# A change to a kernel

A Trainium2 kernel in Tile for eight cores. Each change is traced through the code before it is run; then its result is given, and at the end why.

## The inputs

From the reference program:

~~~python
kernel_name = 'mk_prb_d1_jaxref_r8_d39e0a'
~~~

The reference program's inputs, by name, type and shape, before any split over the cores:

~~~text
L0_attn_x: bfloat16 [4, 1024, 128]
L0_attn_w_qkv: bfloat16 [384, 128]
L0_attn_w_proj: bfloat16 [128, 128]
L0_attn_b_proj: bfloat16 [128]
L0_attn_rpe_q_table: bfloat16 [16, 8, 63]
L0_attn_rpe_k_table: bfloat16 [16, 8, 63]
L0_attn_rpe_v_table: bfloat16 [16, 63, 8]
L0_ffn_gate_w: bfloat16 [64, 128]
L0_ffn_gate_b: bfloat16 [64]
L0_ffn_w1: bfloat16 [64, 88, 128]
L0_ffn_w2: bfloat16 [64, 128, 88]
L0_ffn_w3: bfloat16 [64, 88, 128]
L0_ffn_ws1: bfloat16 [176, 128]
L0_ffn_ws2: bfloat16 [128, 176]
L0_ffn_ws3: bfloat16 [176, 128]
~~~

## The kernel

This version passes the check below. Parts that the changes do not touch are left out, as marked.

~~~python
import numpy as np
import concourse.bass as bass
import concourse.tile as tile
from concourse import mybir
BF = mybir.dt.bfloat16
F32 = mybir.dt.float32
I32 = mybir.dt.int32
U32 = mybir.dt.uint32
ACTF = mybir.ActivationFunctionType
ALU = mybir.AluOpType
AX = mybir.AxisListType
SCALE = 8 ** -0.5
EPS = 1e-5
GROUPS = [list(range(8))]
LOW, HIGH = 1e-28, 1e34
FULL = 2304
PR = 15
SAFE = 70.0 ** 2 / 3.0
def input_shard_spec():
    eight = ("core_a", "core_b", "hbm")
    return {
        "L0_ffn_w1": (eight, None, None),
        "L0_ffn_w2": (eight, None, None),
        "L0_ffn_w3": (eight, None, None),
    }
def units_of_bank(b):
    if b == 0:
        return [(J, J, 1, 128 * J, 0) for J in range(4)]
    if b == 1:
        return [(J, J - 1, 1, 128 * (J - 1), 0) for J in range(1, 5)]
    if b == 2:
        return [(0, 1, 1, 0, 1), (1, 2, 1, 128, 1), (2, 3, 1, 256, 1), (0, 3, 1, 384, 1)]
    if b == 3:
        return [(0, 2, 1, 0, 1), (1, 3, 1, 128, 1), (2, 0, 1, 256, 0), (3, 1, 1, 384, 0)]
    if b == 4:
        return [(3, 0, 1, 0, 0), (4, 0, 3, 128, 0)]
    return [(b, 0, 4, 0, 0)]
VIDX = {(0, J): J for J in range(8)}
VIDX.update({(1, J): 8 + J for J in range(3)})
def kernel(tc, ins, outs):
    nc = tc.nc
    V, S, G, T, Y = nc.vector, nc.scalar, nc.gpsimd, nc.tensor, nc.sync
    x = ins["L0_attn_x"][:].flatten_outer_dims()
    out = outs[0]
    pid = nc.partition_id()
    half = pid % 2
    def mm(o, l, r, start=False):
        T.matmul(o, lhsT=l, rhs=r, start=start, stop=True, skip_group_check=True)
    def view(t, offset, dims):
        a = t[:]
        return bass.AP(a.tensor, offset, [list(a.ap[0])] + [list(d) for d in dims])
    def flat(t):
        return t[:].rearrange("p a b -> p (a b)")
    with (
# ... lines 55 to 60 left out
        tc.tile_pool(name="dram", bufs=1, space=bass.MemoryType.DRAM) as D,
    ):
        def banks(*shapes):
            t = PS.tile([128, 2, 512], F32, name="bk", tag="s", bufs=3)
            res = []
            for k_, shape in enumerate(shapes):
                a = t[:shape[0], k_, 0:int(np.prod(shape[1:]))]
                res.append(a.rearrange("p (a b) -> p a b", a=shape[1]) if len(shape) == 3 else a)
            return res
        def bank(shape=(128, 512)):
            return banks(shape)[0]
        def single(name):
            return PM.tile([128, 512], F32, name=name, tag="m")
        xt = C.tile([128, 8, 128], BF, name="xt")
        Y.dma_start(out=xt[:, 0:4], in_=x[bass.ds(pid * 512, 512), :].rearrange("(p t) c -> p t c", t=4))
        S.dma_start(out=xt[:, 4:8], in_=x[bass.ds((pid // 2) * 1024 + (1 - half) * 512, 512), :].rearrange("(p t) c -> p t c", t=4))
        wqkv = C.tile([128, 3, 128], BF, name="wqkv")
        Y.dma_start(out=wqkv[:], in_=ins["L0_attn_w_qkv"][:, :].rearrange("(a p) c -> p a c", p=128))
        rk_in = C.tile([128, 63], BF, name="rk_in")
        S.dma_start(out=rk_in[:], in_=ins["L0_attn_rpe_k_table"][:, :, :].rearrange("h d m -> (h d) m"))
        rq_in = C.tile([128, 63], BF, name="rq_in")
        Y.dma_start(out=rq_in[:], in_=ins["L0_attn_rpe_q_table"][:, :, :].rearrange("h d m -> (h d) m"))
        rv_ap = ins["L0_attn_rpe_v_table"][:, :, :]
        rvn = C.tile([128, 2, 128], BF, name="rvn")
        for j in range(2):
            S.dma_start(out=rvn[:, j].rearrange("p (h d) -> p h d", d=8), in_=rv_ap[:, 62 * j, :][None].to_broadcast([128, 16, 8]))
        rv_in = C.tile([16, 63, 8], BF, name="rv_in")
        Y.dma_start(out=rv_in[:], in_=rv_ap)
        gw_in = C.tile([64, 128], BF, name="gw_in")
        Y.dma_start(out=gw_in[:], in_=ins["L0_ffn_gate_w"][:, :])
        gb = C.tile([128, 64], BF, name="gb")
        Y.dma_start(out=gb[:], in_=ins["L0_ffn_gate_b"][None, :].to_broadcast([128, 64]))
        wp_in = C.tile([128, 128], BF, name="wp_in")
        bp_in = C.tile([1, 128], BF, name="bp_in")
        ws1_in = C.tile([88, 2, 128], BF, name="ws1_in")
        ws3_in = C.tile([88, 2, 128], BF, name="ws3_in")
        ws2_in = C.tile([128, 176], BF, name="ws2_in")
        w1_in = C.tile([88, 8, 128], BF, name="w1_in")
        w3_in = C.tile([88, 8, 128], BF, name="w3_in")
        w2_in = C.tile([128, 8, 88], BF, name="w2_in")
        def late_loads():
            Y.dma_start(out=wp_in[:], in_=ins["L0_attn_w_proj"][:, :])
            Y.dma_start(out=bp_in[:], in_=ins["L0_attn_b_proj"][None, :])
            Y.dma_start(out=ws1_in[:], in_=ins["L0_ffn_ws1"][:, :].rearrange("(a p) c -> p a c", p=88))
            Y.dma_start(out=ws3_in[:], in_=ins["L0_ffn_ws3"][:, :].rearrange("(a p) c -> p a c", p=88))
            Y.dma_start(out=ws2_in[:], in_=ins["L0_ffn_ws2"][:, :])
            Y.dma_start(out=w1_in[:], in_=ins["L0_ffn_w1"][:, :, :].rearrange("e i c -> i e c"))
            Y.dma_start(out=w3_in[:], in_=ins["L0_ffn_w3"][:, :, :].rearrange("e i c -> i e c"))
            Y.dma_start(out=w2_in[:], in_=ins["L0_ffn_w2"][:, :, :].rearrange("e d i -> d e i"))
        def iota(shape, pattern, base, cm, name, dt=F32):
            t_ = C.tile(shape, dt, name=name)
            G.iota(t_[:], pattern, base=base, channel_multiplier=cm, allow_small_or_imprecise_dtypes=True)
            return t_
        def zero(t, eng=None):
            a = t[:]
            if len(a.shape) == 3:
                a = a.rearrange("p a b -> p (a b)")
            elif len(a.shape) == 4:
                a = a.rearrange("p a b c -> p (a b c)")
            (eng or G).memset(a.bitcast(U32), 0)
        mhalf = C.tile([128, 4], F32, name="mhalf")
        G.memset(mhalf[:], -0.5)
        warm = C.tile([128, 512], BF, name="warm")
        G.memset(warm[:].bitcast(U32), 0)
        def dummies(n):
            pw = single("pw")
            for _ in range(n):
                mm(pw[:], warm[:, 0:128], warm[:], start=True)
# ... lines 129 to 133 left out
        rtab = C.tile([128, 5, 32], F32, name="rtab")
# ... lines 135 to 141 left out
        vvs = C.tile([128, 11, 16, 32], BF, name="vv")
        ones2 = float(np.array([0x3F803F80], np.uint32).view(np.float32)[0])
        G.memset(vvs[:, 4:8].rearrange("p a b c -> p (a b c)").bitcast(F32), ones2)
        io16 = C.tile([128, 512], BF, name="io16", tag="sN")
        G.iota(io16[:], [[0, 32], [1, 16]], base=0, channel_multiplier=0, allow_small_or_imprecise_dtypes=True)
        tq_p = C.tile([128, 320], BF, name="tq_p")
        tk_p = C.tile([128, 288], BF, name="tk_p")
        zero(tq_p)
        zero(tk_p)
        G.memset(vvs[:, 0:4].rearrange("p a b c -> p (a b c)").bitcast(F32), ones2)
        G.memset(vvs[:, 8:11].rearrange("p a b c -> p (a b c)").bitcast(F32), ones2)
        kds = [C.tile([128, 4, 34, 32], BF, name=f"kd{i}") for i in range(2)]
        qds = [C.tile([128, 4, 512], BF, name=f"qd{i}") for i in range(2)]
        pv = PB.tile([16, 320, 8], BF, name="pv", tag="big", bufs=1)
        bts = [C.tile([128, 16, 32], BF, name=f"bt{i}") for i in range(2)]
        kA, qA, tqs, tks, tvs, E = {}, {}, {}, {}, {}, {}
        arr, wA = {}, {}
        ORDERED = {mybir.EngineType.PE, mybir.EngineType.DVE, mybir.EngineType.Activation, mybir.EngineType.SP, mybir.EngineType.Pool}
        with tc.manual_schedule(engines=ORDERED):
            for nm in ("k", "q"):
                arr[nm] = C.tile([128, 16, 32], BF, name="arr_" + nm, tag={"k": "sG", "q": "sH"}[nm])
                zero(arr[nm], V)
            onesr = C.tile([1, 128], BF, name="onesr")
            V.memset(onesr[:], 1.0)
            ones128 = C.tile([128, 1], BF, name="ones128")
            V.memset(ones128[:], 1.0)
            bad = C.tile([128, 4, 16], BF, name="bad")
            odd = C.tile([128, 2], F32, name="odd")
            V.tensor_copy(odd[:, 0:1], odd_tab[:, bass.ds(pid, 1)])
            natp = C.tile([128, 1], F32, name="natp")
# ... lines 172 to 175 left out
            pint = C.tile([128, 4], I32, name="pint")
            for j, (op_, val) in enumerate(((ALU.bitwise_and, 31), (ALU.arith_shift_right, 3), (ALU.bitwise_and, 7), (ALU.bitwise_and, 63))):
                V.tensor_scalar(pint[:, j:j + 1], iopi[:], val, None, op0=op_)
            perm = C.tile([128, 128], BF, name="perm")
            V.tensor_scalar(perm[:], iof[:], natp[:], None, op0=ALU.is_equal)
            pf = C.tile([128, 4], F32, name="pf")
            V.tensor_copy(pf[:], pint[:])
            r31, pdiv8, pmod8, pmod64 = (pf[:, j:j + 1] for j in range(4))
            ident = C.tile([128, 128], BF, name="ident")
            V.tensor_scalar(ident[:], iof[:], iop[:], None, op0=ALU.is_equal)
            hm = C.tile([128, 16], F32, name="hm")
            V.tensor_scalar(hm[:], iof[:, :16], pdiv8, None, op0=ALU.is_equal)
            V.tensor_scalar(arr["k"][:, :, 0:8], iof[:].rearrange("p (h d) -> p h d", d=8), iop[:], None, op0=ALU.is_equal)
            def rsqrt(va, n, name, fill=(), steps=3):
                fill = list(fill)
                def other():
                    if fill:
                        fill.pop(0)()
                yi = C.tile([128, n], I32, name=name + "_yi")
                V.tensor_scalar(yi[:], va.bitcast(I32), 1, None, op0=ALU.logical_shift_right)
                other()
                y = C.tile([128, n], F32, name=name + "_y")
# ... lines 198 to 204 left out
            def newton(y, va, n, name, other=lambda: None):
                t_ = C.tile([128, n], F32, name=name + "_t")
                V.scalar_tensor_tensor(t_[:], y[:], -0.5, y[:], op0=ALU.mult, op1=ALU.mult)
                other()
                V.tensor_tensor(t_[:], t_[:], va, op=ALU.mult)
                other()
                y2 = C.tile([128, n], F32, name=name + "_y")
                V.scalar_tensor_tensor(y2[:], t_[:], 1.5, y[:], op0=ALU.add, op1=ALU.mult)
                other()
                return y2
            def norm(src, n, name, fill=(), steps=3):
                st = C.tile([128, n, 6], F32, name=name + "_st")
                mv = C.tile([128, n, 2], F32, name=name + "_mv")
# ... lines 218 to 221 left out
                va = C.tile([128, n], F32, name=name + "_va")
                V.tensor_scalar(va[:], mv[:, :, 1], EPS, None, op0=ALU.add)
                if steps == 0:
                    rs = C.tile([128, n], F32, name=name + "_rs")
# ... lines 226 to 228 left out
            rk = C.tile([128, 63], F32, name="rk")
            rq = C.tile([128, 63], F32, name="rq")
            blend = {}
            def eff1(nm, src):
                blend[nm] = C.tile([128, 63], F32, name=nm + "_t")
                V.tensor_scalar(blend[nm][:], src[:], is_even, None, op0=ALU.mult)
            def eff2(nm, src, dst):
                V.scalar_tensor_tensor(dst[:], src[:, ::-1], is_odd, blend[nm][:], op0=ALU.mult, op1=ALU.add)
            def arow(nm, row, tab, m):
                V.tensor_scalar(arr[nm][:, :, row], hm[:], tab[:, m:m + 1], SCALE, op0=ALU.mult, op1=ALU.mult)
            oh32 = C.tile([128, 32], F32, name="oh32")
            rtmp = C.tile([128, 5, 32], F32, name="rtmp")
            rowi = C.tile([128, 5], F32, name="rowi")
# ... lines 242 to 246 left out
            V.tensor_scalar(oh32[:], iof[:, :32], r31, None, op0=ALU.is_equal)
            V.tensor_tensor(rtmp[:], rtab[:], oh32[:].unsqueeze(1).to_broadcast([128, 5, 32]), op=ALU.mult)
            V.tensor_reduce(rowi[:], rtmp[:], axis=AX.X, op=ALU.add)
            kon, qm0, qc0, qm1, qc1 = (rowi[:, j:j + 1] for j in range(5))
            dummies(9)
            wT = C.tile([128, 3, 128], BF, name="wT")
# ... lines 253 to 258 left out
            nmr = C.tile([128, 8], F32, name="nmr")
            V.scalar_tensor_tensor(nmr[:], mv[:, :, 0], -1.0, rs[:], op0=ALU.mult, op1=ALU.mult)
            xnb = C.tile([128, 1024], BF, name="xnb", tag="sA")
            for t in (4, 5, 6):
                S.activation(xnb[:, t * 128:t * 128 + 128], xt[:, t], ACTF.Identity, scale=rs[:, t:t + 1], bias=nmr[:, t:t + 1])
            for t in (7, 0, 1, 2, 3):
                V.tensor_scalar(xnb[:, t * 128:t * 128 + 128], xt[:, t], mv[:, t, 0:1], rs[:, t:t + 1], op0=ALU.subtract, op1=ALU.mult)
            def wslice(nm, g):
                return wA0[:, {"k": 0, "q": 1}[nm]] if g == 0 else wA[nm][:, g * 128 - 128:g * 128]
            def weights_qk():
                ps = banks((128, 384), (128, 384))
                for p_, (nm, i) in zip(ps, (("k", 1), ("q", 0))):
                    mm(p_, wqkv[:, i], flat(arr[nm])[:, 128:512], start=True)
                for p_, nm in zip(ps, ("k", "q")):
                    wA[nm] = C.tile([128, 384], BF, name="wA_" + nm)
                    S.copy(wA[nm][:], p_)
            xnT = C.tile([128, 1024], BF, name="xnT")
# ... lines 276 to 282 left out
            def project(g, hf):
                if hf:
                    kA[g] = PB.tile([128, 1024], BF, name="kA", bufs=2)
                    qA[g] = PB.tile([128, 2, 512], BF, name="qA", bufs=2)
                    pk, pq = bank(), single("pq")[:]
                else:
                    pk = bank()
                mm(pk, wslice("k", g), xnT[:, hf * 512:hf * 512 + 512], start=True)
                if hf:
                    mm(pq, wslice("q", g), xnT[:, 0:512], start=True)
                S.activation(kA[g][:, hf * 512:hf * 512 + 512], pk, ACTF.Identity, bias=kon)
                if hf:
                    V.tensor_scalar(qA[g][:, 0], pq, qm0, qc0, op0=ALU.mult, op1=ALU.add)
                    V.tensor_scalar(qA[g][:, 1, 128:512], pq[:, 128:512], qm1, qc1, op0=ALU.mult, op1=ALU.add)
        k8_d = D.tile([8, 16, 544], BF, name="k8_d")
        q8_d = D.tile([8, 16, 512], BF, name="q8_d")
        k8 = C.tile([128, 544], BF, name="k8", tag="sD")
        q8 = C.tile([128, 512], BF, name="q8", tag="sE")
        tq_d = D.tile([8, 16, 320], BF, name="tq_d")
        tk_d = D.tile([8, 16, 288], BF, name="tk_d")
        mask16 = C.tile([128, 512], BF, name="mask16")
        sel = C.tile([128, 32], BF, name="sel")
        def near_k():
            pa, pb = banks((128, 512), (128, 32))
            mm(pa, wT[:, 1], xnT[:, 0:512], start=True)
            mm(pb, wT[:, 1], xnT[:, 512:544], start=True)
            V.tensor_copy(k8[:, 0:512], pa)
            V.tensor_copy(k8[:, 512:544], pb)
            Y.dma_start(out=k8_d[:].rearrange("d h n -> h d n"), in_=k8[:, 0:544])
        def near_q():
            p_ = bank()
            mm(p_[:], wT[:, 0], xnT[:, 0:512], start=True)
            V.tensor_scalar(q8[:], p_[:], SCALE, None, op0=ALU.mult)
            Y.dma_start(out=q8_d[:].rearrange("d h n -> h d n"), in_=q8[:])
        with tc.manual_schedule(engines=ORDERED):
# ... lines 318 to 320 left out
            wA0 = C.tile([128, 2, 128], BF, name="wA0")
            S.copy(wA0[:], pA[:])
            dummies(1)
            project(0, 1)
            near_k()
            near_q()
            zero(kds[0])
            G.memset(pv[:].rearrange("h u d -> h (u d)").bitcast(U32), 0)
            rs = newton(rs, va[:], 8, "ln2")
            for t in range(4):
                E["xn32", t] = C.tile([128, 128], F32, name=f"xn32_{t}", tag=f"sx{t}")
                G.tensor_scalar(E["xn32", t][:], xt[:, t], mv[:, t, 0:1], rs[:, t:t + 1], op0=ALU.subtract, op1=ALU.mult)
        def near_tables():
            V.tensor_scalar(tk_p[:, 127:188], rq[:, 1:62], rq[:, 0:1], SCALE, op0=ALU.subtract, op1=ALU.mult)
            V.tensor_scalar(tk_p[:, 188:286], rq[:, 62:63].to_broadcast([128, 98]), rq[:, 0:1], SCALE, op0=ALU.subtract, op1=ALU.mult)
            V.tensor_scalar(tk_p[:, 0:30], rq[:, 32:62], rq[:, 62:63], SCALE, op0=ALU.subtract, op1=ALU.mult)
            Y.dma_start(out=tk_d[:].rearrange("d h u -> h d u"), in_=tk_p[:])
            V.tensor_scalar(tq_p[:, 97:158], rk[:, 1:62], rk[:, 62:63], None, op0=ALU.subtract)
            V.tensor_scalar(tq_p[:, 0:97], rk[:, 0:1].to_broadcast([128, 97]), rk[:, 62:63], None, op0=ALU.subtract)
            V.tensor_scalar(tq_p[:, 287:317], rk[:, 1:31], rk[:, 0:1], None, op0=ALU.subtract)
            Y.dma_start(out=tq_d[:].rearrange("d h u -> h d u"), in_=tq_p[:])
            l15 = C.tile([128, 1], F32, name="l15")
# ... lines 343 to 345 left out
        def expand(g, masks=True):
            krep = PB.tile([128, 4, 544], BF, name="krep", bufs=1)
            qrep = PB.tile([128, 4, 512], BF, name="qrep", bufs=1)
            tqs[g] = PB.tile([128, 4, 320], BF, name="tqx", bufs=2)
            tks[g] = PB.tile([128, 4, 288], BF, name="tkx", bufs=2)
            for dst, d_, n, step in ((krep, k8_d, 544, 0), (qrep, q8_d, 512, 0), (tks[g], tk_d, 288, 1), (tqs[g], tq_d, 320, 1)):
                a = d_[:]
                m = 4 * n - 16 * step
                src = bass.AP(a.tensor, a.offset + 4 * g * n, [[step, 16], [16 * n, 8], [1, m]])
                Y.dma_start(out=flat(dst)[:, 0:m], in_=src)
            E["krep", g], E["qrep", g] = krep, qrep
        def mask_k(g):
            kd, krep = kds[g % 2], E["krep", g]
            V.tensor_tensor(kd[:, :, :, 0:16], krep[:].rearrange("p h (b l) -> p h b l", l=16), mask16[:, 0:16].unsqueeze(1).unsqueeze(1).to_broadcast([128, 4, 34, 16]), op=ALU.mult)
        def mask_q(g):
            qd, qrep = qds[g % 2], E["qrep", g]
            V.tensor_tensor(qd[:], qrep[:], mask16[:].unsqueeze(1).to_broadcast([128, 4, 512]), op=ALU.mult)
        rvt = C.tile([128, 2, 128], F32, name="rvt", tag="sI")
        rvrow = C.tile([128, 2, 128], F32, name="rvrow", tag="sJ")
        def value_rows():
            V.tensor_scalar(rvt[:], rvn[:, ::-1], is_even, None, op0=ALU.mult)
            V.scalar_tensor_tensor(rvrow[:], rvn[:], is_odd, rvt[:], op0=ALU.mult, op1=ALU.add)
        def values(side, J0, n):
            p_ = single("pvr")[:].rearrange("p (a b) -> p a b", a=4)
            for k_ in range(n):
                J = J0 + k_
                mm(p_[:, k_], xnT[:, J * 128:J * 128 + 128], wT[:, 2], start=(k_ == 0))
            i = VIDX[(side, J0)]
            V.tensor_tensor(vvs[:, i:i + n, :, 0:8], p_[:, 0:n].rearrange("p n (h d) -> p n h d", d=8), rvrow[:, side].rearrange("p (h d) -> p h d", d=8).unsqueeze(1).to_broadcast([128, n, 16, 8]), op=ALU.add)
        pv_d = D.tile([16, 320, 8], BF, name="pv_d")
        def value_tables():
            rv_t = C.tile([16, 63, 8], F32, name="rv_t", tag="sL")
            V.tensor_scalar(rv_t[:], rv_in[:], is_even[:16], None, op0=ALU.mult)
            rv = C.tile([16, 63, 8], F32, name="rv", tag="sM")
            V.scalar_tensor_tensor(rv[:], rv_in[:, ::-1, :], is_odd[:16], rv_t[:], op0=ALU.mult, op1=ALU.add)
            G.tensor_tensor(pv[:, 97:158], rv[:, 1:62], rv[:, 62:63].to_broadcast([16, 61, 8]), op=ALU.subtract)
            G.tensor_tensor(pv[:, 0:97], rv[:, 0:1].to_broadcast([16, 97, 8]), rv[:, 62:63].to_broadcast([16, 97, 8]), op=ALU.subtract)
            G.tensor_tensor(pv[:, 287:317], rv[:, 1:31], rv[:, 0:1].to_broadcast([16, 30, 8]), op=ALU.subtract)
            Y.dma_start(out=pv_d[:], in_=pv[:])
            for i in range(2):
                zero(bts[i])
            zero(kds[1])
        def load_tv(g):
            a = pv_d[:]
            tvs[g] = PB.tile([128, 4, 190, 8], BF, name="tvx", bufs=2)
            src = bass.AP(a.tensor, a.offset + 4 * g * 320 * 8, [[8, 128], [320 * 8, 4], [1, 190 * 8]])
            Y.dma_start(out=tvs[g][:].rearrange("p h u d -> p h (u d)"), in_=src)
        pidf = C.tile([128, 1], F32, name="pidf")
        ident32 = C.tile([128, 128], F32, name="ident32")
        upper = C.tile([128, 128], BF, name="upper")
        asel = C.tile([128, 4, 128], BF, name="asel")
        def late_constants():
            V.tensor_copy(pidf[:], pid_tab[:, bass.ds(pid, 1)])
            V.tensor_scalar(ident32[:], iof[:], iop[:], None, op0=ALU.is_equal)
            V.tensor_scalar(upper[:], iof[:], iop[:], None, op0=ALU.is_ge)
        def proj_constants():
            zero(asel, V)
            V.tensor_scalar(asel[:].rearrange("p g (h r) -> p (g h) r", r=32)[:, :, 0:8], iof[:].rearrange("p (h d) -> p h d", d=8), iop[:], None, op0=ALU.is_equal)
        def token_numbers():
            E["u32t"] = u32t = C.tile([128, 32], F32, name="u32t")
            G.tensor_scalar(u32t[:], iof[:, :32], r31, None, op0=ALU.is_ge)
            E["slot_e"] = iota([128, 2, 128], [[2, 2], [1, 2], [0, 64]], 0, 0, "slot_e")
            E["e_of"] = iota([128, 4], [[2, 4]], 0, 0, "e_of")
            E["iob"] = iob = C.tile([128, 512], BF, name="iob", tag="sN")
            G.iota(iob[:], [[1, 512]], base=-256, channel_multiplier=0, allow_small_or_imprecise_dtypes=True)
        wpP = C.tile([128, 4, 128], BF, name="wpP")
        oT = [C.tile([128, 2, 512], BF, name=f"oT{g}") for g in range(4)]
        def scores(items, ps):
            uns = [units_of_bank(b) for b, h in items]
            for n in range(4):
                for k_, (b, h) in enumerate(items):
                    if n < len(uns[k_]):
                        J, it, nit, col, side = uns[k_][n]
                        g, r = h // 4, 32 * (h % 4)
                        mm(ps[k_][:, col:col + 128 * nit], kA[g][r:r + 32, J * 128:J * 128 + 128], qA[g][r:r + 32, side, it * 128:(it + nit) * 128], start=(n == 0))
        def op(grp, n, o, l, r, start=False):
            return (grp, max(n, 60), lambda: mm(o, l, r, start=start))
        def near_ops(b, h, ps, full):
            if b > 2:
                return []
            kd, tk, tq = kds[(h // 4) % 2], tks[h // 4], tqs[h // 4]
            hh = h % 4
            p4 = ps.rearrange("p (j c) -> p j c", c=128)
            qh = qds[(h // 4) % 2][:, hh].rearrange("p (t c l) -> p t c l", c=8, l=16)
            ops = []
            def kb(grp, col, n, jb, sec, c):
                if full:
                    return
                blk = view(kd, (hh * 34 + jb) * 32 + 16 * sec, [[1, 32]])
                ops.append(op(grp, n, ps[32 * grp:32 * grp + 32, col:col + n], blk, tk[:, hh, c:c + n]))
            def qb(cb, c, t0, nt):
                if full:
                    mm(p4[:, 0:nt, 16 * cb:16 * cb + 16], tq[:, hh, c:c + 128], qh[:, t0:t0 + nt, cb, :])
# ... lines 439 to 458 left out
        def value_ops(b, h, pr, av, started):
            ops = []
            r = 32 * (h % 4)
            for J, it, nit, col, side in units_of_bank(b):
                ops.append(op(h % 4, 128 * nit, av[r:r + 32, it * 128:(it + nit) * 128], vvs[:, VIDX[(side, J)], h, :], pr[:, col:col + 128 * nit], start=(h not in started)))
                started.add(h)
            return ops
        def table_ops(h, P, te):
            t4 = te[:].rearrange("p (t c) -> p t c", c=128)
            P0, P1, P2 = (p_.rearrange("p (j c) -> p j c", c=128) for p_ in P)
            def part(cb, lo, t0, nt, src, first=False):
                l = tvs[h // 4][:, h % 4, lo:lo + 16, :].rearrange("p u d -> p (u d)")
                mm(t4[:, t0:t0 + nt, 16 * cb:16 * cb + 16], l, src[:, 0:nt, 16 * cb:16 * cb + 16], start=first)
            for cb in range(8):
                part(cb, 112 - 16 * cb, 0, 4, P0, cb == 0)
            for cb in (6, 7):
                part(cb, 240 - 16 * cb, 0, 4, P1)
            for cb in (0, 1):
                part(cb, 174 - 16 * cb, 1, 3, P2)
# ... lines 478 to 490 left out
        flag = C.tile([1, 1], F32, name="flag")
        flagi = C.tile([1, 1], I32, name="flagi")
        def finish_group(g, av, check):
            at = W.tile([128, 512], F32, name="at", tag="at", bufs=1)
            V.transpose(at[:], av[:])
            a3 = at[:].rearrange("p (n r) -> p n r", r=32)
            rec = W.tile([128, 16], F32, name="rec", bufs=2)
            V.reciprocal(rec[:], a3[:, :, 8])
            if check:
                inside = W.tile([128, 16], F32, name="inside", bufs=2)
# ... lines 501 to 506 left out
        def count_bad():
            pb = bank((1, 64))
            mm(pb, ones128[:], bad[:].rearrange("p g n -> p (g n)"), start=True)
            V.tensor_reduce(flag[:], pb, axis=AX.X, op=ALU.add)
            V.tensor_copy(flagi[:], flag[:])
        def attend(groups, items, hooks):
# ... lines 513 to 517 left out
            while len(done_groups) < len(groups) or step <= max(hooks, default=0):
# ... lines 519 to 521 left out
                if quad:
                    pair = [PS.tile([128, 2, 512], F32, name="s", tag="s", bufs=3) for _ in range(2)]
                    scores(quad, [pair[k_ // 2][:, k_ % 2] for k_ in range(4)])
                    cols += 512
                    prs = [PB.tile([128, 2, 512], BF, name="pr", bufs=PR) for _ in range(2)]
# ... lines 527 to 547 left out
                for b, h in [e for e in ready if e[1] // 4 in todo_g][:8 if step < len(items) // 4 - 1 else 16]:
                    g = h // 4
                    if g not in avs:
                        avs[g] = PAV.tile([128, 512], F32, name="av")
# ... lines 552 to 565 left out
                for h, te in masks:
                    tm = W.tile([128, 512], BF, name="tm", bufs=3)
# ... lines 568 to 584 left out
        def mix(g, stag):
            return [(stag[hh][k_], 4 * g + hh) for k_ in range(len(stag[0])) for hh in range(4)]
        STAG = [[0, 1, 2, 5, 6, 7, 3, 4], [5, 0, 1, 2, 6, 7, 3, 4], [5, 6, 7, 0, 1, 2, 3, 4], [5, 6, 7, 3, 0, 1, 2, 4]]
# ... lines 588 to 592 left out
        gx = C.tile([128, 512], F32, name="gx", tag="sF")
        gxb = C.tile([128, 512], BF, name="gxb", tag="sK")
        gwT = C.tile([128, 64], F32, name="gwT")
        cum_d = D.tile([8, 8, 512], BF, name="cum_d")
        def softmax64(pl, n, name):
            mx = C.tile([128, n], F32, name=name + "_mx")
            V.tensor_reduce(mx[:], pl, axis=AX.X, op=ALU.max)
            sc = C.tile([128, n, 64], F32, name=name + "_sc", tag="sI")
            V.tensor_tensor(sc[:], pl, mx[:].unsqueeze(2).to_broadcast([128, n, 64]), op=ALU.subtract)
            return sc
        def softmax64b(sc, n, name):
            S.activation(sc[:], sc[:], ACTF.Exp)
            sm = C.tile([128, n], F32, name=name + "_sm")
            V.tensor_reduce(sm[:], sc[:], axis=AX.X, op=ALU.add)
            V.reciprocal(sm[:], sm[:])
            return sm
        def gate1b():
            p_, pg = banks((128, 64), (128, 4, 128))
            mm(p_, gw_in[:], ident[:64, :64], start=True)
            for t in range(4):
                mm(pg[:, t], E["xn32", t][:], ident32[:], start=(t == 0))
            V.tensor_copy(gwT[:], p_)
            V.tensor_copy(gx[:].rearrange("p (q t) -> p q t", t=4), pg[:].rearrange("p t q -> p q t"))
            G.tensor_copy(gxb[:], gx[:])
            E["gwTb"] = C.tile([128, 64], BF, name="gwTb")
            G.tensor_copy(E["gwTb"][:], gwT[:])
        def gate2a():
            pl = single("pl")[:, 0:256].rearrange("p (a b) -> p a b", a=4)
            for t in range(4):
                mm(pl[:, t], gx[:, t * 128:t * 128 + 128], gwT[:], start=(t == 0))
            E["gate"] = softmax64(pl, 4, "gate")
        def gate2c():
            sc = E["gate"]
            sm = softmax64b(sc, 4, "gate")
            mt = C.tile([128, 4, 64], F32, name="mt")
            top = C.tile([128, 4, 8], F32, name="top")
            msel = C.tile([128, 4, 64], BF, name="msel")
            V.tensor_tensor(mt[:], sc[:], sm[:].unsqueeze(2).to_broadcast([128, 4, 64]), op=ALU.mult)
            V.tensor_tensor(mt[:], mt[:], gb[:].unsqueeze(1).to_broadcast([128, 4, 64]), op=ALU.add)
            for t in range(4):
                V.max(top[:, t], mt[:, t])
            V.tensor_tensor(msel[:], mt[:], top[:, :, 5:6].to_broadcast([128, 4, 64]), op=ALU.is_ge)
            E["msel"] = msel
        def gate2b():
            msel = E["msel"]
            pc = single("pc")[:64]
            for t in range(4):
                mm(pc[:, t * 128:t * 128 + 128], msel[:, t], upper[:], start=(t == 0))
            cum = C.tile([64, 512], BF, name="cum", tag="sE")
            V.tensor_copy(cum[:], pc)
            with tc.collective(replica_groups=GROUPS, shared_outs=[cum_d[:]], sems=1) as cc:
                (recv,) = cc.sems
                cc.remote_dma_broadcast_einops(cum_d[:], cum[:], remote_sem=recv, rearrange="R (S e) f -> S e R f")
                cc.wait_inc(recv, 16, acquire=[cum_d[:]])
        w1T = C.tile([128, 8, 88], BF, name="w1T")
        w3T = C.tile([128, 8, 88], BF, name="w3T")
        s1T = C.tile([128, 2, 88], BF, name="s1T")
        s3T = C.tile([128, 2, 88], BF, name="s3T")
        s2T = C.tile([88, 2, 128], BF, name="s2T")
        def weights_up(src, dst):
            ps = banks((128, 4, 88), (128, 4, 88))
            for j in range(2):
                for e in range(4):
                    mm(ps[j][:, e], src[:, 4 * j + e], ident[:88, :88], start=(e == 0))
            for j in range(2):
                S.copy(dst[:, 4 * j:4 * j + 4], ps[j])
        def weights_down():
            E["w2T"] = C.tile([88, 8, 128], BF, name="w2T", tag="sA")
            ps = banks((88, 4, 128), (88, 4, 128))
            for j in range(2):
                for e in range(4):
                    mm(ps[j][:, e], w2_in[:, 4 * j + e], ident[:], start=(e == 0))
            for j in range(2):
                S.copy(E["w2T"][:, 4 * j:4 * j + 4], ps[j])
        def weights_shared():
            pu, pd = banks((128, 4, 88), (88, 2, 128))
            for a in range(2):
                mm(pu[:, a], ws1_in[:, a], ident[:88, :88], start=(a == 0))
                mm(pu[:, 2 + a], ws3_in[:, a], ident[:88, :88])
                mm(pd[:, a], ws2_in[:, a * 88:a * 88 + 88], ident[:], start=(a == 0))
            S.copy(s1T[:], pu[:, 0:2])
            S.copy(s3T[:], pu[:, 2:4])
            S.copy(s2T[:], pd)
        def weights_out():
            wpT = C.tile([128, 128], BF, name="wpT")
            p_ = bank((128, 4, 128))
            mm(p_[:, 0], wp_in[:], ident[:], start=True)
            S.copy(wpT[:], p_[:, 0])
            E["wpT"] = wpT
        def weights_out2():
            wpT = E["wpT"]
            p_ = bank((128, 4, 128))
            for g in range(4):
                mm(p_[:, g], asel[:, g], wpT[:], start=(g == 0))
            S.copy(wpP[:], p_[:])
        def swiglu(p1, p3, dst):
            th = W.tile([88, 512], F32, name="th", tag="at", bufs=1)
            S.activation(th[:], p1, ACTF.Tanh, scale=0.5)
            V.scalar_tensor_tensor(th[:], th[:], 1.0, p1, op0=ALU.add, op1=ALU.mult)
            V.scalar_tensor_tensor(dst, th[:], 0.5, p3, op0=ALU.mult, op1=ALU.mult)
        hs = {}
        def shared_up(a):
            hs[a] = C.tile([88, 512], BF, name=f"hs{a}", tag=("sG", "sH")[a])
            p1, p3 = banks((88, 512), (88, 512))
            mm(p1, s1T[:, a], gxb[:], start=True)
            mm(p3, s3T[:, a], gxb[:], start=True)
            swiglu(p1, p3, hs[a][:])
        def shared_down():
            E["acc"] = acc = C.tile([128, 4, 128], F32, name="acc", tag="sF")
            pz = bank((128, 4, 128))
            for t in range(4):
                mm(pz[:, t], onesr[:], bp_in[:], start=(t == 0))
                for a in range(2):
                    mm(pz[:, t], hs[a][:, t::4], s2T[:, a])
            V.tensor_tensor(acc[:], pz[:], xt[:, 0:4], op=ALU.add)
        def slots1():
            crows = cum_d[:].rearrange("e r (k f) -> (e r k) f", f=128)
            E["crows"] = crows
            cr = C.tile([128, 2, 128], BF, name="cr")
            G.dma_start(out=cr[:], in_=crows.rearrange("(a p) f -> p a f", p=128))
            ei = C.tile([128, 2], I32, name="ei")
            V.tensor_scalar(ei[:, 0:1], iopi[:], 5, None, op0=ALU.arith_shift_right)
            V.tensor_scalar(ei[:, 1:2], iopi[:], 6, None, op0=ALU.arith_shift_right)
            ef = C.tile([128, 2], F32, name="ef")
            V.tensor_copy(ef[:], ei[:])
            u32t, slot_e, e_of = (E[k_] for k_ in ("u32t", "slot_e", "e_of"))
            esel = C.tile([128, 2, 128], BF, name="esel")
            V.tensor_scalar(esel[:], slot_e[:], ef[:, 0:1], None, op0=ALU.is_equal)
            V.tensor_scalar(e_of[:], e_of[:], ef[:, 1:2], None, op0=ALU.add)
            E.update(cr=cr, esel=esel)
        def slots2a():
            E["cw"] = cw = C.tile([128, 2, 32], BF, name="cw")
            for a in range(2):
                V.tensor_scalar(cw[:, a], E["u32t"][:], E["cr"][:, a, 127:128], None, op0=ALU.mult)
        def slots2():
            cw, esel, e_of, crows = (E[k_] for k_ in ("cw", "esel", "e_of", "crows"))
            pre = bank((128, 4, 32))
            for k_ in range(4):
                mm(pre[:, k_], esel[:, k_ % 2], cw[:, k_ // 2], start=(k_ == 0))
            full_t = C.tile([128, 4, 32], F32, name="full_t")
            V.tensor_scalar(full_t[:], pre[:], pmod64, None, op0=ALU.is_le)
            ntile = C.tile([128, 4], F32, name="ntile")
            V.tensor_reduce(ntile[:], full_t[:], axis=AX.X, op=ALU.add)
            V.tensor_tensor(full_t[:], full_t[:], pre[:], op=ALU.mult)
            rank = C.tile([128, 4], F32, name="rank")
            V.tensor_reduce(rank[:], full_t[:], axis=AX.X, op=ALU.max)
            V.tensor_scalar(rank[:], rank[:], -1.0, pmod64, op0=ALU.mult, op1=ALU.add)
            rowf = C.tile([128, 4], F32, name="rowf")
            V.tensor_scalar(rowf[:], ntile[:], 31.0, None, op0=ALU.min)
            V.scalar_tensor_tensor(rowf[:], e_of[:], 32.0, rowf[:], op0=ALU.mult, op1=ALU.add)
            rowu = C.tile([128, 4], U32, name="rowu")
            V.tensor_copy(rowu[:], rowf[:])
            gr = C.tile([128, 4, 128], BF, name="gr", tag="sM")
            for k_ in range(4):
                G.indirect_dma_start(out=gr[:, k_], out_offset=None, in_=crows, in_offset=bass.IndirectOffsetOnAxis(ap=rowu[:, k_:k_ + 1], axis=0))
            E.update(ntile=ntile, rank=rank, gr=gr)
        def slots3():
            ntile, rank, gr = E["ntile"], E["rank"], E["gr"]
            tin_f = C.tile([128, 4], F32, name="tin_f")
            junk = C.tile([128, 128], BF, name="junk")
            for k_ in range(4):
                V.tensor_scalar(junk[:], gr[:, k_], rank[:, k_:k_ + 1], 0.0, op0=ALU.is_le, op1=ALU.add, accum_out=tin_f[:, k_:k_ + 1])
            tok = C.tile([128, 4], F32, name="tok")
            V.scalar_tensor_tensor(tok[:], ntile[:], 128.0, tin_f[:], op0=ALU.mult, op1=ALU.add)
            toku = C.tile([128, 4], U32, name="toku")
            tokc = C.tile([128, 4], F32, name="tokc")
            V.tensor_scalar(tokc[:], tok[:], 4095.0, None, op0=ALU.min)
            V.tensor_copy(toku[:], tokc[:])
            xe = C.tile([128, 4, 128], BF, name="xe", tag="sL")
# ... lines 762 to 764 left out
        E["ally"] = ally = PB.tile([128, 8, 528], BF, name="ally", tag="big", bufs=1)
        def expert1a():
            xe = E["xe"]
            E["emv"], _, E["ers"] = norm([xe[:, k_] for k_ in range(4)], 4, "eln", steps=0)
        def expert1c():
            xe, emv, ers = E["xe"], E["emv"], E["ers"]
            E["xn"] = [C.tile([128, 128], BF, name=f"xne{k_}", tag=f"sx{k_}") for k_ in range(4)]
            for k_ in range(4):
                V.tensor_scalar(E["xn"][k_][:], xe[:, k_], emv[:, k_, 0:1], ers[:, k_:k_ + 1], op0=ALU.subtract, op1=ALU.mult)
        def expert1b():
            xeT = C.tile([128, 512], BF, name="xeT")
            pe = bank((128, 4, 128))
            for k_ in range(4):
                mm(pe[:, k_], E["xn"][k_][:], ident[:], start=(k_ == 0))
            S.copy(xeT[:], flat(pe))
            E["xeT"] = xeT
        def expert2():
            xeT = E["xeT"]
            gwTb = E["gwTb"]
            pl2 = bank((128, 4, 64))
            for k_ in range(4):
                mm(pl2[:, k_], xeT[:, k_ * 128:k_ * 128 + 128], gwTb[:], start=(k_ == 0))
            E["eg"] = softmax64(pl2[:], 4, "eg")
        def expert2b():
            sc2, e_of = E["eg"], E["e_of"]
            sm2 = softmax64b(sc2, 4, "eg")
            eg = C.tile([128, 4], F32, name="eg")
            V.scalar_tensor_tensor(eg[:], pidf[:].to_broadcast([128, 4]), 8.0, e_of[:], op0=ALU.mult, op1=ALU.add)
            wsl = C.tile([128, 4], F32, name="wsl")
            for k_ in range(4):
                oh = W.tile([128, 64], F32, name="oh")
                V.scalar_tensor_tensor(oh[:], iof[:, :64], eg[:, k_:k_ + 1], sc2[:, k_], op0=ALU.is_equal, op1=ALU.mult)
                V.tensor_reduce(wsl[:, k_:k_ + 1], oh[:], axis=AX.X, op=ALU.add)
            V.tensor_tensor(wsl[:], wsl[:], sm2[:], op=ALU.mult)
            E["wsl"] = wsl
        def expert3():
            xeT = E["xeT"]
            E["he"] = C.tile([88, 512], BF, name="he", tag="sC")
            ps = banks((88, 512), (88, 512))
            for p_, w_ in zip(ps, (w1T, w3T)):
                for e in range(8):
                    mm(p_[:, 64 * e:64 * e + 64], w_[:, e], xeT[:, 64 * e:64 * e + 64], start=(e == 0))
            swiglu(ps[0], ps[1], E["he"][:])
        def expert4():
# ... lines 809 to 813 left out
            pay = C.tile([128, 4, 132], BF, name="pay")
            zero(pay)
            for k_ in range(4):
                V.tensor_scalar(pay[:, k_, 0:128], py[:, k_], wsl[:, k_:k_ + 1], None, op0=ALU.mult)
# ... lines 818 to 824 left out
        def combine1():
            rel = C.tile([128, 32], F32, name="rel")
            V.scalar_tensor_tensor(rel[:], al4[:, :, 128], 128.0, al4[:, :, 129], op0=ALU.mult, op1=ALU.add)
            offs = C.tile([128, 1], F32, name="offs")
            V.tensor_scalar(offs[:], pidf[:], -512.0, -256.0, op0=ALU.mult, op1=ALU.add)
            V.tensor_scalar(rel[:], rel[:], offs[:], None, op0=ALU.add)
            E["rel"] = rel
            E["pm"] = single("pm")
        ohs = {}
        def combine2(s0, s1):
            for s_ in sorted(ohs):
                mm(E["pm"][:], al4[:, s_, 0:128], ohs.pop(s_)[:], start=(s_ == 0))
            for s_ in range(s0, s1):
                ohs[s_] = W.tile([128, 512], BF, name="ohs", bufs=7)
                (G if s_ % 5 == 4 else V).tensor_scalar(ohs[s_][:], E["iob"][:], E["rel"][:, s_:s_ + 1], None, op0=ALU.is_equal)
        def combine3():
            E["yT"] = C.tile([128, 512], BF, name="yT", tag="sK")
            S.copy(E["yT"][:], E["pm"][:])
        lo = half * 512
        def project_out(po, gs, first):
            for g in gs:
                of = oT[g][:].rearrange("p a n -> p (a n)")
                for t in range(4):
                    mm(po[:, t], of[:, bass.ds(lo + t, 128, step=4)], wpP[:, g], start=(first and g == gs[0] and t == 0))
        def early_out():
            E["po"] = po = bank((128, 4, 128))
            project_out(po, (0, 1, 2), True)
            for t in range(4):
                mm(po[:, t], E["yT"][:, t::4], ident[:])
        hooks = {
            0: [near_tables, weights_qk, value_rows, lambda: values(0, 4, 4)],
            1: [lambda: expand(0), lambda: project(1, 1), late_constants, value_tables],
            2: [gate1b, lambda: values(0, 0, 4), lambda: load_tv(0)],
            3: [gate2a, lambda: project(0, 0), lambda: mask_k(0)],
            4: [lambda: mask_q(0), lambda: expand(1), gate2c, lambda: values(1, 0, 3)],
            5: [token_numbers, late_loads],
            6: [gate2b, lambda: project(1, 0), slots1],
            7: [lambda: load_tv(1)],
            8: [lambda: mask_k(1)],
            9: [lambda: mask_q(1), lambda: expand(2), weights_shared],
            10: [slots2a, lambda: load_tv(2), lambda: shared_up(0)],
            11: [slots2, lambda: project(2, 1)],
            12: [lambda: project(2, 0), lambda: mask_k(2)],
            13: [lambda: mask_q(2), lambda: expand(3), proj_constants],
            14: [slots3, lambda: shared_up(1)],
            15: [lambda: weights_up(w1_in, w1T)],
            16: [lambda: weights_up(w3_in, w3T), lambda: load_tv(3)],
            17: [expert1a, lambda: project(3, 1)],
            18: [expert1c, lambda: mask_k(3)],
            19: [expert1b, lambda: mask_q(3)],
            20: [expert2, lambda: project(3, 0)],
            21: [expert3, expert2b],
            22: [weights_down],
# ... lines 878 to 890 left out
        def row_max(g):
            pmx = single("pmx")
            for hh in range(4):
# ... lines 894 to 908 left out
                rm = W.tile([128, 4], F32, name="rm", bufs=2)
# ... lines 910 to 915 left out
        fin = C.tile([128, 512], BF, name="fin")
        def last_out():
            po = E["po"]
            project_out(po, (3,), False)
            V.tensor_tensor(fin[:], flat(E["acc"]), flat(po), op=ALU.add)
        with tc.manual_schedule(engines=ORDERED):
            last_out()
            some_bad = nc.values_load(flagi[:1, 0:1], min_val=0, max_val=8192)
            with tc.If(some_bad > 0, preferred_fallthrough_block=False):
                mx = PB.tile([128, 512], F32, name="mx", tag="big", bufs=1)
                nmt = C.tile([128, 4, 32], BF, name="nmt", tag="sG")
                zero(nmt, V)
                for g in range(4):
                    project(g, 1)
                    project(g, 0)
                    expand(g)
                    load_tv(g)
                    mask_k(g)
                    mask_q(g)
                    row_max(g)
                    attend([g], mix(g, STAG), {})
                early_out()
                last_out()
        every = PB.tile([128, 8, 512], BF, name="every", tag="big", bufs=1)
# ... lines 940 to 945 left out
        Y.dma_start(out=dst, in_=every[:])
~~~

## The check

Each version is built for the chip and then run in the instruction-level simulator with its race detector on. The run must end, and the outputs must be finite and agree with the reference within bounds. A version can fail by a data race, a semaphore race, a deadlock, NaN or inf, wrong values, a read of memory that it has not written, or a refusal by the build. The simulator fills memory that was never written with NaN and refuses most reads of bytes that still belong to an earlier tile. Tile gives a tile its slot at its first write; tiles of one tag take their slots in the order in which the code first writes them, while other ready work may be reordered; a deadlock over slots is found when the kernel is built. The race detector takes semaphore waits and drains, with what follows from them, as order. Queue order serves between TensorE's matmuls and transposes, except in the row-tile case below; on another engine it does not order a compute instruction's write after an earlier compute instruction's read, whatever the distance. It also counts as data races, when nothing orders them, two engines on one PSUM bank and 32-partition quadrant, reads included; two matmuls from different row tiles of one tiling mode into one bank and quadrant; and two Pool instructions in which different Q7 cores both read or both write the same 16 partitions, the cores being counted from each operand's start partition. A wait on an engine's compute instruction covers its earlier compute instructions. Most reads of SBUF or PSUM bytes last written under another tensor's name are refused, padding included.

## Change 1, to the kernel above

~~~diff
--- before.py
+++ after.py
@@ -99,11 +99,12 @@
         w3_in = C.tile([88, 8, 128], BF, name="w3_in")
         w2_in = C.tile([128, 8, 88], BF, name="w2_in")
         def late_loads():
-            Y.dma_start(out=wp_in[:], in_=ins["L0_attn_w_proj"][:, :])
-            Y.dma_start(out=bp_in[:], in_=ins["L0_attn_b_proj"][None, :])
             Y.dma_start(out=ws1_in[:], in_=ins["L0_ffn_ws1"][:, :].rearrange("(a p) c -> p a c", p=88))
             Y.dma_start(out=ws3_in[:], in_=ins["L0_ffn_ws3"][:, :].rearrange("(a p) c -> p a c", p=88))
             Y.dma_start(out=ws2_in[:], in_=ins["L0_ffn_ws2"][:, :])
+        def late_loads2():
+            Y.dma_start(out=wp_in[:], in_=ins["L0_attn_w_proj"][:, :])
+            Y.dma_start(out=bp_in[:], in_=ins["L0_attn_b_proj"][None, :])
             Y.dma_start(out=w1_in[:], in_=ins["L0_ffn_w1"][:, :, :].rearrange("e i c -> i e c"))
             Y.dma_start(out=w3_in[:], in_=ins["L0_ffn_w3"][:, :, :].rearrange("e i c -> i e c"))
             Y.dma_start(out=w2_in[:], in_=ins["L0_ffn_w2"][:, :, :].rearrange("e d i -> d e i"))
@@ -300,6 +301,7 @@
         q8 = C.tile([128, 512], BF, name="q8", tag="sE")
         tq_d = D.tile([8, 16, 320], BF, name="tq_d")
         tk_d = D.tile([8, 16, 288], BF, name="tk_d")
+        pv_d = D.tile([16, 320, 8], BF, name="pv_d")
         mask16 = C.tile([128, 512], BF, name="mask16")
         sel = C.tile([128, 32], BF, name="sel")
         def near_k():
@@ -308,12 +310,26 @@
             mm(pb, wT[:, 1], xnT[:, 512:544], start=True)
             V.tensor_copy(k8[:, 0:512], pa)
             V.tensor_copy(k8[:, 512:544], pb)
-            Y.dma_start(out=k8_d[:].rearrange("d h n -> h d n"), in_=k8[:, 0:544])
+            E["k8"] = lambda: Y.dma_start(out=k8_d[:].rearrange("d h n -> h d n"), in_=k8[:, 0:544])
         def near_q():
             p_ = bank()
             mm(p_[:], wT[:, 0], xnT[:, 0:512], start=True)
             V.tensor_scalar(q8[:], p_[:], SCALE, None, op0=ALU.mult)
-            Y.dma_start(out=q8_d[:].rearrange("d h n -> h d n"), in_=q8[:])
+            E["q8"] = lambda: Y.dma_start(out=q8_d[:].rearrange("d h n -> h d n"), in_=q8[:])
+        def value_tables():
+            rv_t = C.tile([16, 63, 8], F32, name="rv_t", tag="sL")
+            G.tensor_scalar(rv_t[:], rv_in[:], is_even[:16], None, op0=ALU.mult)
+            rv = C.tile([16, 63, 8], F32, name="rv", tag="sM")
+            G.scalar_tensor_tensor(rv[:], rv_in[:, ::-1, :], is_odd[:16], rv_t[:], op0=ALU.mult, op1=ALU.add)
+            rvd = C.tile([16, 1, 8], F32, name="rvd")
+            G.tensor_tensor(rvd[:], rv[:, 0:1], rv[:, 62:63], op=ALU.subtract)
+            G.tensor_tensor(pv[:, 97:158], rv[:, 1:62], rv[:, 62:63].to_broadcast([16, 61, 8]), op=ALU.subtract)
+            G.tensor_copy(pv[:, 0:97], rvd[:].to_broadcast([16, 97, 8]))
+            G.tensor_tensor(pv[:, 287:317], rv[:, 1:31], rv[:, 0:1].to_broadcast([16, 30, 8]), op=ALU.subtract)
+        def late_zeros():
+            for i in range(2):
+                zero(bts[i])
+            zero(kds[1])
         with tc.manual_schedule(engines=ORDERED):
             pA = bank((128, 2, 128))
             for j, (nm, i) in enumerate((("k", 1), ("q", 0))):
@@ -324,8 +340,9 @@
             project(0, 1)
             near_k()
             near_q()
+            G.memset(pv[:, 158:320].rearrange("h u d -> h (u d)").bitcast(U32), 0)
+            value_tables()
             zero(kds[0])
-            G.memset(pv[:].rearrange("h u d -> h (u d)").bitcast(U32), 0)
             rs = newton(rs, va[:], 8, "ln2")
             for t in range(4):
                 E["xn32", t] = C.tile([128, 128], F32, name=f"xn32_{t}", tag=f"sx{t}")
@@ -339,6 +356,10 @@
             V.tensor_scalar(tq_p[:, 0:97], rk[:, 0:1].to_broadcast([128, 97]), rk[:, 62:63], None, op0=ALU.subtract)
             V.tensor_scalar(tq_p[:, 287:317], rk[:, 1:31], rk[:, 0:1], None, op0=ALU.subtract)
             Y.dma_start(out=tq_d[:].rearrange("d h u -> h d u"), in_=tq_p[:])
+            Y.dma_start(out=pv_d[:], in_=pv[:])
+            load_tv(0)
+            E["k8"]()
+            E["q8"]()
             l15 = C.tile([128, 1], F32, name="l15")
             V.tensor_scalar(l15[:], pdiv8, -1.0, 15.0, op0=ALU.mult, op1=ALU.add)
             V.tensor_scalar(mask16[:], io16[:], l15[:], None, op0=ALU.is_equal)
@@ -372,19 +393,6 @@
                 mm(p_[:, k_], xnT[:, J * 128:J * 128 + 128], wT[:, 2], start=(k_ == 0))
             i = VIDX[(side, J0)]
             V.tensor_tensor(vvs[:, i:i + n, :, 0:8], p_[:, 0:n].rearrange("p n (h d) -> p n h d", d=8), rvrow[:, side].rearrange("p (h d) -> p h d", d=8).unsqueeze(1).to_broadcast([128, n, 16, 8]), op=ALU.add)
-        pv_d = D.tile([16, 320, 8], BF, name="pv_d")
-        def value_tables():
-            rv_t = C.tile([16, 63, 8], F32, name="rv_t", tag="sL")
-            V.tensor_scalar(rv_t[:], rv_in[:], is_even[:16], None, op0=ALU.mult)
-            rv = C.tile([16, 63, 8], F32, name="rv", tag="sM")
-            V.scalar_tensor_tensor(rv[:], rv_in[:, ::-1, :], is_odd[:16], rv_t[:], op0=ALU.mult, op1=ALU.add)
-            G.tensor_tensor(pv[:, 97:158], rv[:, 1:62], rv[:, 62:63].to_broadcast([16, 61, 8]), op=ALU.subtract)
-            G.tensor_tensor(pv[:, 0:97], rv[:, 0:1].to_broadcast([16, 97, 8]), rv[:, 62:63].to_broadcast([16, 97, 8]), op=ALU.subtract)
-            G.tensor_tensor(pv[:, 287:317], rv[:, 1:31], rv[:, 0:1].to_broadcast([16, 30, 8]), op=ALU.subtract)
-            Y.dma_start(out=pv_d[:], in_=pv[:])
-            for i in range(2):
-                zero(bts[i])
-            zero(kds[1])
         def load_tv(g):
             a = pv_d[:]
             tvs[g] = PB.tile([128, 4, 190, 8], BF, name="tvx", bufs=2)
@@ -723,7 +731,7 @@
         def slots2a():
             E["cw"] = cw = C.tile([128, 2, 32], BF, name="cw")
             for a in range(2):
-                V.tensor_scalar(cw[:, a], E["u32t"][:], E["cr"][:, a, 127:128], None, op0=ALU.mult)
+                G.tensor_scalar(cw[:, a], E["u32t"][:], E["cr"][:, a, 127:128], None, op0=ALU.mult)
         def slots2():
             cw, esel, e_of, crows = (E[k_] for k_ in ("cw", "esel", "e_of", "crows"))
             pre = bank((128, 4, 32))
@@ -853,27 +861,27 @@
                 mm(po[:, t], E["yT"][:, t::4], ident[:])
         hooks = {
             0: [near_tables, weights_qk, value_rows, lambda: values(0, 4, 4)],
-            1: [lambda: expand(0), lambda: project(1, 1), late_constants, value_tables],
-            2: [gate1b, lambda: values(0, 0, 4), lambda: load_tv(0)],
+            1: [lambda: expand(0), lambda: project(1, 1), late_constants, late_zeros],
+            2: [gate1b, lambda: values(0, 0, 4)],
             3: [gate2a, lambda: project(0, 0), lambda: mask_k(0)],
             4: [lambda: mask_q(0), lambda: expand(1), gate2c, lambda: values(1, 0, 3)],
-            5: [token_numbers, late_loads],
+            5: [token_numbers],
             6: [gate2b, lambda: project(1, 0), slots1],
-            7: [lambda: load_tv(1)],
+            7: [late_loads, lambda: load_tv(1)],
             8: [lambda: mask_k(1)],
-            9: [lambda: mask_q(1), lambda: expand(2), weights_shared],
-            10: [slots2a, lambda: load_tv(2), lambda: shared_up(0)],
-            11: [slots2, lambda: project(2, 1)],
-            12: [lambda: project(2, 0), lambda: mask_k(2)],
-            13: [lambda: mask_q(2), lambda: expand(3), proj_constants],
-            14: [slots3, lambda: shared_up(1)],
-            15: [lambda: weights_up(w1_in, w1T)],
-            16: [lambda: weights_up(w3_in, w3T), lambda: load_tv(3)],
+            9: [lambda: mask_q(1), lambda: expand(2)],
+            10: [slots2a, weights_shared],
+            11: [slots2, lambda: shared_up(0), late_loads2],
+            12: [lambda: project(2, 1), lambda: shared_up(1)],
+            13: [lambda: project(2, 0), lambda: mask_k(2)],
+            14: [lambda: mask_q(2), slots3, lambda: load_tv(2)],
+            15: [lambda: weights_up(w1_in, w1T), lambda: expand(3)],
+            16: [lambda: weights_up(w3_in, w3T), proj_constants],
             17: [expert1a, lambda: project(3, 1)],
             18: [expert1c, lambda: mask_k(3)],
             19: [expert1b, lambda: mask_q(3)],
             20: [expert2, lambda: project(3, 0)],
-            21: [expert3, expert2b],
+            21: [expert3, expert2b, lambda: load_tv(3)],
             22: [weights_down],
             23: [expert4],
             24: [weights_out],
~~~

### Trace

1. Hunks in order.
- `late_loads` is split: it keeps `ws1_in`, `ws3_in`, `ws2_in`; `late_loads2` takes `wp_in`, `bp_in`, `w1_in`, `w3_in`, `w2_in`.
- `pv_d` is declared earlier, beside `tk_d`.
- The DMAs out of `k8` and `q8` become lambdas in `E["k8"]`, `E["q8"]`.
- `value_tables` moves up, its two blends go from Vector to Pool, and a tile `rvd` [16, 1, 8] F32 is added. `late_zeros` takes the zeroing of `bts` and `kds[1]`.
- The setup block zeroes only `pv[:, 158:320]`, calls `value_tables`, then zeroes `kds[0]`.
- `near_tables` issues `pv_d`, `load_tv(0)`, then the k8 and q8 stores.
- The old `value_tables` is removed.
- `slots2a` moves to Pool.
- Hooks 1 to 21 are rearranged.

2. Late loads. Is each weight loaded before its reader in code order? `ws*_in` load at step 7, and `weights_shared` reads them at 10. `w1_in` and `w3_in` load at 11, read at 15 and 16. `w2_in` is read at 22 by `weights_down`, and `wp_in` at 24 by `weights_out`. `bp_in` is read by `shared_down`, which none of the printed hooks 0 to 24 calls. The readers stay behind the loads, and Tile supplies the DMA waits for these tiles.

3. Does `pv` keep an unwritten byte now that the memset is partial? `pv` is [16, 320, 8]. The memset covers u 158 to 319. `pv[:, 97:158]` covers 97 to 157, and `pv[:, 0:97]` covers 0 to 96. The union is 0 to 319. `pv[:, 287:317]` overwrites part of the zeros, after the memset in code order. All 320 rows reach `pv_d`.

4. Is the U32 bitcast legal? The slice has 162 × 8 = 1296 bf16 per partition, which is 648 words. It starts at 158 × 8 × 2 = 2528 bytes, a multiple of 4. `(u d)` merges, since u steps 8 elements and d has 8.

5. Values. `rvd` holds `rv[:, 0:1]` minus `rv[:, 62:63]` in F32, and the copy broadcasts it over 97 rows with a cast to bf16. The old line computed the same F32 difference in each row and cast it on output. The blend has the same operands and operations in the same order. No number changes beyond rounding.

6. Operands on Pool. `rv_in`, `rv_t`, `rv`, `rvd`, `pv`, `is_even` and `is_odd` must be SBUF for Pool, which has no PSUM path. The first five are tiles of `C` or `PB`, while PSUM tiles come from `PS`, `PM` and `PAV`. The scalars' assignment is left out; `odd` is a `C` tile and the natural source. All operands start at partition 0 with 16 partitions, so Q7 core 0 alone does the work and the cross-core hazard that the Trainium skill describes for consecutive Pool instructions does not arise. The Trainium skill does not say whether Pool takes `scalar_tensor_tensor` with a reversed middle dim; the printed code shows Pool doing `tensor_scalar` with pointers and `tensor_tensor`. A residual build risk stays.

7. Is there a wait cycle in the setup block? Pool now needs `rv_in` (a Y load issued at the start) and the parity scalars (Vector, in the preceding block). Both are earlier in code. After that come `zero(kds[0])` and the `xn32` tiles, which need `rs` from Vector's `newton`. Vector needs nothing of `value_tables`. No edge goes backward.

8. Slots. `rv_t` has tag "sL" and `rv` has "sM". The other printed tenants are `xe` (slots3, step 14) and `gr` (slots2, step 11), both later in first-write order. `pv` holds "big" until its DMA at step 0, and `ally` comes much later. `rvd` adds 32 bytes before any padding, small growth.

9. Now `near_tables`. `load_tv` is a closure defined further down; near_tables runs only when hook 0 fires, after all definitions. `tvs[0]` takes a first slot of two. Is the read of `pv_d` ordered behind its store? The skill states that two DMAs on one queue are not ordered; Tile tracks the DRAM tile `pv_d`, so `load_tv(0)` gets a wait on the store. The furthest element is, for h = 15, (127 + 189) × 8 + 7 = 2535, inside 2560.

10. The deferred k8 and q8 stores. Who reads `k8_d` first? `expand(0)` in hook 1, after hook 0. Can another tile take `q8`'s slot "sE" in between? `cum` is the other printed tenant, first written at step 6, after the store. `k8` under "sD" has no printed successor. The Y queue now waits on Pool's tables ahead of k8; that costs time, but Pool does not wait on those stores.

11. `late_zeros` sits where `value_tables` was, at hook 1, with the same Pool memsets. `mask_k(1)` at step 8 is the first printed writer over `kds[1]`, so the zeros precede it.

12. `slots2a` on Pool: `cw` bf16, `u32t` F32 and `cr` bf16 are SBUF. The pointer `cr[:, a, 127:128]` is bf16. The skill allows a scalar at its own dtype for Vector and is silent for Pool: a second small build risk. Ordering: `cr` is loaded by a Pool-issued DMA in `slots1` at 6, and its wait becomes Pool's at 10. Could Pool then hold up the collective feeding `cum_d`? `gate2b` precedes `slots1` in code on every core, so each core's send comes before its Pool wait. No cycle. `slots2` reads `cw` on TensorE at 11, a tracked dependency.

13. Group rotation. There are 32 items per group, four per step, so groups 2 and 3 occupy steps 16–23 and 24–31. `tvx` has two slots: `load_tv(2)` moves from 10 to 14 and `load_tv(3)` from 16 to 21. Later requests only ease the slot wait. Are they late for the readers? Group 2's STAG places banks 0, 1, 2 at steps 19 to 21; group 3's at 28 to 30. Both loads precede those. The exact drain of table work is in left-out parts of `attend`.

14. `krep` and `qrep` have one slot each. `expand(2)` at 9, `mask_k(2)` at 13, `mask_q(2)` at 14, `expand(3)` at 15, `mask_k(3)` at 18, `mask_q(3)` at 19. Each expansion follows both readers of the previous one. `kds[0]` is rewritten at 13 after group 0's scores ended at 9, and group 2 needs it from 19.

15. `project(2, 1)` at 12 and `project(2, 0)` at 13 precede group 2's first scores at 16. `kA` allocates at hf 1 first, an order kept. `proj_constants` at 16 precedes `weights_out` at 24.

16. Shared FFN. `weights_shared` at 10 writes `s1T`, `s3T`, `s2T`; `shared_up(0)` at 11 and `shared_up(1)` at 12 read the first two. `hs` takes "sG" and "sH" after `arr`, last read in the printed code by `weights_qk` at 0. `gxb` comes from `gate1b` at 2 and keeps "sK" until `yT`. `th` shares "at" with `finish_group`; `swiglu` opens and finishes its use in one call, so no held slot spans a later request.

17. Weighing: the partial memset of `pv` is the riskiest new access, closed by `G.tensor_copy(pv[:, 0:97], ...)` and the 97:158 subtraction, which meet the memset at 158. The moved stores and loads keep writers before readers. What remains is whether the build accepts the Pool `scalar_tensor_tensor` and the bf16 pointer. No printed line makes either fail, so the forecast is that the version passes, with a refusal by the build as the main alternative.

Verdict before the run: it passes the check (chance of passing: 80 in 100).

### Result

The version was refused by the build.

~~~text
ValueError: I-368: Engine Pool is invalid for TensorScalarPtr instruction. Must be DVE. A scalar_tensor_tensor runs only on the Vector engine (DVE), and the compiler refuses the program. Use nc.vector.scalar_tensor_tensor
~~~

## Trying a fix

Step 6 of the trace named this risk. I-368 refuses TensorScalarPtr on Pool, and `G.scalar_tensor_tensor(rv[:], ...)` is its only printed instance. That instruction must be DVE, so only that blend returns to `V`; `rv_t`, `rvd` and the `pv` writes stay on Pool.

~~~diff
--- before.py
+++ after.py
@@ -321,5 +321,5 @@
             G.tensor_scalar(rv_t[:], rv_in[:], is_even[:16], None, op0=ALU.mult)
             rv = C.tile([16, 63, 8], F32, name="rv", tag="sM")
-            G.scalar_tensor_tensor(rv[:], rv_in[:, ::-1, :], is_odd[:16], rv_t[:], op0=ALU.mult, op1=ALU.add)
+            V.scalar_tensor_tensor(rv[:], rv_in[:, ::-1, :], is_odd[:16], rv_t[:], op0=ALU.mult, op1=ALU.add)
             rvd = C.tile([16, 1, 8], F32, name="rvd")
             G.tensor_tensor(rvd[:], rv[:, 0:1], rv[:, 62:63], op=ALU.subtract)
~~~

The blend returns to the engine that ran it before, with the same operands and values. Vector now waits for Pool's `rv_t`, and Pool waits for Vector's `rv`. Both come before `newton`, and `rv_t` needs nothing later from Vector, so no cycle forms. No tile or slot is added. A refusal of the bf16 pointer in `slots2a` on Pool, or a fault in the rearranged hooks, could still have been hidden; both look less likely than a pass. Chance of passing: 82 in 100.

The patched version passed the check.

The pass confirms that the one line issued on Pool was the refused one, and the patch cures the fault; the patched version was not run on a chip. It gives up a part of the change: half of the blend is back on Vector, whose queue waits there for Pool's `rv_t` before `newton`. "TensorScalarPtr on Pool" is too wide if it is read as any pointer scalar: `G.tensor_scalar` with pointers builds. No other printed place needs mending.

## Why change 1 failed

The rule comes from the build's message: a `scalar_tensor_tensor` is accepted on Vector alone, whatever its operands and memory. Before the change `value_tables` issued this line as `V.scalar_tensor_tensor(rv[:], ...)`, and that engine choice was the only protection. `G.tensor_scalar` with pointer scalars is another form, which the kernel already issued on Pool for `xn32`.

On a chip. The build refuses this version, so no program exists and nothing reaches a chip.

The trace in hindsight. Step 6 reached the right line and left it open as "A residual build risk". It set the reversed dim beside the opcode, but the message objects to the engine and the form. The comparison it began, that Pool does `tensor_scalar` and `tensor_tensor`, was not finished: every printed `scalar_tensor_tensor` of the passing kernel is on `V`, even where neighbouring work goes to `G`. That pattern is a warning, not proof; the rule itself has to be known.

Step 17 then wrote "No printed line makes either fail" and ranked the memset of `pv` above this line, although steps 3 and 4 had closed that memset.

Step 12 counted the bf16 pointer in `slots2a` as a second build risk; the patched version keeps that line and passes, so it was no fault.

Steps 13 and 14 misread `STAG`: `mix` indexes it as `stag[hh][k_]`, so its rows belong to the four heads of a group and not to the groups. In the order that `mix` gives, at four items per step, group 2 meets banks 0 to 2 at steps 16 to 22 and group 3 at 24 to 29, so "19 to 21", "28 to 30" and "from 19" are wrong. The conclusions stand, since `load_tv(2)` at 14 and `load_tv(3)` at 21, like the masks of both groups, still come before those steps.

To carry over. When a change moves an instruction from Vector to Pool, check the instruction form itself against what Pool accepts: the build refuses `scalar_tensor_tensor` there, so that line, as written, stays on Vector, while the `tensor_scalar` beside it here may move.
